# A change to a kernel

A Trainium2 kernel in raw Bass. Each change is traced through the code before it is run; then its result is given, and at the end why.

## The reference

~~~python
import numpy as np
import jax
import jax.numpy as jnp
def _softmax(x, axis=-1):
    return jax.nn.softmax(x, axis=axis)
def _gelu(x):
    return jax.nn.gelu(x, approximate=True)
def _silu(x):
    return jax.nn.silu(x)
def _sigmoid(x):
    return jax.nn.sigmoid(x)
def _layernorm(x, axis=-1, eps=1e-05):
    m = jnp.mean(x, axis=axis, keepdims=True)
    v = jnp.var(x, axis=axis, keepdims=True)
    return (x - m) / jnp.sqrt(v + eps)
def _scatter_add(tgt, idx, src, axis=0):
    return tgt.at[idx].add(src)
def _segment_sum(src, seg, n):
    return jax.ops.segment_sum(src, seg, n)
kernel_name = 'mk_gnn_resnorm_d2_gnn_r32_b1bfe8'
def setup_inputs(seed: int=0):
    np.random.seed(seed)
    _w = jnp.asarray
    def _rec_inputs():
        import jax
        import jax.numpy as jnp
        _gk = jax.random.key(seed)
        x = -0.0004402 + 1 * jax.random.normal(jax.random.fold_in(_gk, 1), (3125, 16), jnp.float32)
        src = jax.random.randint(jax.random.fold_in(_gk, 2), (100000,), 0, 3125, jnp.int32)
        dst = jnp.minimum((3125 * jax.random.uniform(jax.random.fold_in(_gk, 3), (100000,)) ** 2.0).astype(jnp.int32), 99999)
        _o = jnp.argsort(dst, stable=True)
        src = src[_o]
        dst = dst[_o]
        edge_attr_16 = -3.57403e-05 + 0.999761 * jax.random.normal(jax.random.fold_in(_gk, 12), (100000, 16), jnp.float32)
        return (x, src, dst, edge_attr_16)
    x, src, dst, edge_attr_16 = _rec_inputs()
    def _L0_gnn_setup():
        import jax, jax.numpy as jnp
        import numpy as np
        N_NODES = 30000
        N_EDGES = 9375
        IN_FEATS = 16
        OUT_FEATS = 16
        EDGE_DIM = 16
        key = jax.random.key(seed)
        ks = jax.random.split(key, 8)
        feat = jax.random.normal(ks[0], (N_NODES, IN_FEATS), dtype=jnp.float32)
        efeat = jax.random.normal(ks[1], (N_EDGES, EDGE_DIM), dtype=jnp.float32)
        W_msg = jax.random.normal(ks[2], (EDGE_DIM, IN_FEATS * OUT_FEATS), dtype=jnp.float32) * 0.1
        b_msg = jnp.zeros((IN_FEATS * OUT_FEATS,), dtype=jnp.float32)
        W_attn = jax.random.normal(ks[3], (EDGE_DIM, IN_FEATS * OUT_FEATS), dtype=jnp.float32) * 0.1
        b_attn = jnp.zeros((IN_FEATS * OUT_FEATS,), dtype=jnp.float32)
        src = jax.random.randint(ks[4], (N_EDGES,), 0, N_NODES, dtype=jnp.int32)
        dst = jax.random.randint(ks[5], (N_EDGES,), 0, N_NODES, dtype=jnp.int32)
        return {'feat': feat, 'efeat': efeat, 'W_msg': W_msg, 'b_msg': b_msg, 'W_attn': W_attn, 'b_attn': b_attn, 'src': src, 'dst': dst}
    _L0_gnn_all = _L0_gnn_setup()
    _L0_gnn_in = {k: v for k, v in _L0_gnn_all.items() if k in ('W_msg', 'b_msg', 'W_attn', 'b_attn')}
    del _L0_gnn_all
    def _L1_gnn_setup():
        import jax, jax.numpy as jnp
        import numpy as np
        N_NODES = 6250
        N_EDGES = 100000
        F_IN = 16
        N_CLASSES = 16
        def _gin_conv(x, src, dst, eps, wa, ba, wb, bb, n_nodes):
            agg = jax.ops.segment_sum(x[src], dst, num_segments=n_nodes)
            h = (1.0 + eps) * x + agg
            h = jax.nn.relu(h @ wa + ba) @ wb + bb
            return h
        key = jax.random.key(seed)
        ks = jax.random.split(key, 8)
        s = 1.0 / np.sqrt(F_IN)
        return {'x': jax.random.normal(ks[0], (N_NODES, F_IN), dtype=jnp.float32), 'edge_index': jax.random.randint(ks[1], (2, N_EDGES), 0, N_NODES, dtype=jnp.int32), 'eps1': jnp.zeros((), dtype=jnp.float32), 'w1a': jax.random.normal(ks[2], (F_IN, 16), dtype=jnp.float32) * s, 'b1a': jnp.zeros((16,), dtype=jnp.float32), 'w1b': jax.random.normal(ks[3], (16, 16), dtype=jnp.float32) * 0.25, 'b1b': jnp.zeros((16,), dtype=jnp.float32), 'eps2': jnp.zeros((), dtype=jnp.float32), 'w2a': jax.random.normal(ks[4], (16, N_CLASSES), dtype=jnp.float32) * 0.25, 'b2a': jnp.zeros((N_CLASSES,), dtype=jnp.float32), 'w2b': jax.random.normal(ks[5], (N_CLASSES, N_CLASSES), dtype=jnp.float32) * 0.25, 'b2b': jnp.zeros((N_CLASSES,), dtype=jnp.float32)}
    _L1_gnn_all = _L1_gnn_setup()
    _L1_gnn_in = {k: v for k, v in _L1_gnn_all.items() if k in ('eps1', 'w1a', 'b1a', 'w1b', 'b1b', 'eps2', 'w2a', 'b2a', 'w2b', 'b2b')}
    del _L1_gnn_all
    return {'x': x, 'src': src, 'dst': dst, 'edge_attr_16': edge_attr_16, 'L0_gnn_W_msg': _L0_gnn_in['W_msg'], 'L0_gnn_b_msg': _L0_gnn_in['b_msg'], 'L0_gnn_W_attn': _L0_gnn_in['W_attn'], 'L0_gnn_b_attn': _L0_gnn_in['b_attn'], 'L1_gnn_eps1': _L1_gnn_in['eps1'], 'L1_gnn_w1a': _L1_gnn_in['w1a'], 'L1_gnn_b1a': _L1_gnn_in['b1a'], 'L1_gnn_w1b': _L1_gnn_in['w1b'], 'L1_gnn_b1b': _L1_gnn_in['b1b'], 'L1_gnn_eps2': _L1_gnn_in['eps2'], 'L1_gnn_w2a': _L1_gnn_in['w2a'], 'L1_gnn_b2a': _L1_gnn_in['b2a'], 'L1_gnn_w2b': _L1_gnn_in['w2b'], 'L1_gnn_b2b': _L1_gnn_in['b2b']}
def reference(x, src, dst, edge_attr_16, L0_gnn_W_msg, L0_gnn_b_msg, L0_gnn_W_attn, L0_gnn_b_attn, L1_gnn_eps1, L1_gnn_w1a, L1_gnn_b1a, L1_gnn_w1b, L1_gnn_b1b, L1_gnn_eps2, L1_gnn_w2a, L1_gnn_b2a, L1_gnn_w2b, L1_gnn_b2b):
    import jax
    import jax.numpy as jnp
    def _L0_gnn_ref(feat, efeat, W_msg, b_msg, W_attn, b_attn, src, dst):
        import jax, jax.numpy as jnp
        import numpy as np
        N_NODES = 30000
        N_EDGES = 9375
        IN_FEATS = 16
        OUT_FEATS = 16
        EDGE_DIM = 16
        N, in_f = feat.shape
        E = efeat.shape[0]
        w_m = (efeat @ W_msg + b_msg).reshape(E, in_f, -1)
        w_a = (efeat @ W_attn + b_attn).reshape(E, in_f, -1)
        h_src = feat[src][:, :, None]
        e1 = w_m * h_src
        e2 = w_a * h_src
        seg_max = jax.ops.segment_max(e2, dst, num_segments=N)
        ex = jnp.exp(e2 - seg_max[dst])
        denom = jax.ops.segment_sum(ex, dst, num_segments=N)
        attn = ex / denom[dst]
        ft = jax.ops.segment_sum(e1 * attn, dst, num_segments=N)
        return ft.sum(axis=1)
    def _L1_gnn_ref(x, edge_index, eps1, w1a, b1a, w1b, b1b, eps2, w2a, b2a, w2b, b2b):
        import jax, jax.numpy as jnp
        import numpy as np
        N_NODES = 6250
        N_EDGES = 100000
        F_IN = 16
        N_CLASSES = 16
        def _gin_conv(x, src, dst, eps, wa, ba, wb, bb, n_nodes):
            agg = jax.ops.segment_sum(x[src], dst, num_segments=n_nodes)
            h = (1.0 + eps) * x + agg
            h = jax.nn.relu(h @ wa + ba) @ wb + bb
            return h
        src, dst = (edge_index[0], edge_index[1])
        n = x.shape[0]
        h = jax.nn.relu(_gin_conv(x, src, dst, eps1, w1a, b1a, w1b, b1b, n))
        h = _gin_conv(h, src, dst, eps2, w2a, b2a, w2b, b2b, n)
        return jax.nn.log_softmax(h, axis=1)
    edge_index = jnp.stack([src, dst])
    x = _layernorm(x + _L0_gnn_ref(x, edge_attr_16, L0_gnn_W_msg, L0_gnn_b_msg, L0_gnn_W_attn, L0_gnn_b_attn, src, dst), axis=-1)
    x = _layernorm(x + _L1_gnn_ref(x, edge_index, L1_gnn_eps1, L1_gnn_w1a, L1_gnn_b1a, L1_gnn_w1b, L1_gnn_b1b, L1_gnn_eps2, L1_gnn_w2a, L1_gnn_b2a, L1_gnn_w2b, L1_gnn_b2b), axis=-1)
    return x
_drawn_inputs = setup_inputs
def setup_inputs(seed=0):
    import zlib
    import numpy as np
    out = dict(_drawn_inputs(seed))
    spreads = {'L0_gnn_b_msg': (0.0, 0.1),
     'L0_gnn_b_attn': (0.0, 0.1),
     'L1_gnn_b1a': (0.0, 0.8),
     'L1_gnn_b1b': (0.0, 0.549),
     'L1_gnn_b2a': (0.0, 2.0),
     'L1_gnn_b2b': (0.0, 2.0)}
    factors = {}
    for name, (base, spread) in spreads.items():
        noise = np.random.default_rng([zlib.crc32(name.encode()), seed]).standard_normal(out[name].shape)
        drawn = base * np.exp(spread * noise) if base else spread * noise
        out[name] = jnp.asarray(drawn.astype(out[name].dtype))
    for name, factor in factors.items():
        out[name] = (out[name] * factor).astype(out[name].dtype)
    return out
~~~

## The kernel

This version passes the check below. Parts that the changes do not touch are left out, as marked.

~~~python
from contextlib import ExitStack
import concourse.bass as bass
from concourse import mybir
F32 = mybir.dt.float32
BF16 = mybir.dt.bfloat16
FP16 = mybir.dt.float16
I32 = mybir.dt.int32
ALU = mybir.AluOpType
ACT = mybir.ActivationFunctionType
AX = mybir.AxisListType
P = 128
N = 3125
E = 100000
F = 16
C = F * F
NT = -(-N // P)
NP = NT * P
G = 8
PAIRS = G // 2
GROUPS = (E + N * (G - 1)) // G
T = -(-GROUPS // (3 * P)) * 3
S = T * P
ROW = 100
KROWS = 100
SR = 256
SROWS = -(-E // SR)
STEPS = -(-(T + NT) // 4) * 4
WIN = 20
NW = NP // WIN
WG = 16
CW = WIN * NT
EU = 3
UNITS = -(-E // (EU * P))
RT = E // (EU * P) + NW
RC = -(-RT // P)
LOOPS = ((E // G) // (3 * P) + 1, T // 3)
JOINS = ((E // G // P + NT + 3) // 4, STEPS // 4)
CH = 3 * P
BIG = 1.0e30
FAR = 3.0e38
HBLK = G * P
NBLK = -(-E // HBLK)
HST = 5
HCH = 7
HPRE = 9
HSTEPS = 96
PREP = 8
PP = 125
PC = E // PP // PREP
EPS = 1e-5
EXACT = 256
BLOCKS = [(n0, min(512, NP - n0)) for n0 in range(0, NP, 512)]
NB = len(BLOCKS)
assert NBLK <= HSTEPS + 2 and HSTEPS <= 3 * LOOPS[0] and GROUPS <= S and PP * PC * PREP == E and NW % WG == 0 and NW * WIN == NP
def ge(eng, sema, value):
    if not isinstance(value, int) or value > 0:
        eng.wait_ge(sema, value)
def program(nc, x, src, dst, ef, w_msg, b_msg, w_att, b_att, gin, out):
    with ExitStack() as ctx:
        def sem(name):
            return ctx.enter_context(nc.semaphore(name))
        def sb(name, shape, dt, at=ctx):
            return at.enter_context(nc.sbuf_tensor(name, shape, dt))
        def dram(name, shape, dt):
            return nc.dram_tensor(name, shape, dt).ap()
        edge_rows = dram("edge_rows", (E + G, ROW), BF16)
        h_rows = dram("h_rows", (NBLK * HBLK, F), F32)
        dst_rows = dram("dst_rows", (SROWS + 1, SR), I32)
        src_rows = dram("src_rows", (SROWS + 1, SR), I32)
        start_row_d = dram("start_row_d", (NP + 8,), F32)
        g0_row_d = dram("g0_row_d", (NP,), F32)
        slot_row_d = dram("slot_row_d", (NP,), F32)
        group_table = dram("group_table", (S, 4), F32)
# ... lines 74 to 78 left out
        quad = ctx.enter_context(nc.psum_tensor("quad", [P, 4, 512], F32))
        bank = [quad[:, i, :] for i in range(4)] + [ctx.enter_context(nc.psum_tensor(f"bank{i}", [P, 512], F32)) for i in range(4, 8)]
# ... lines 81 to 95 left out
        h_stage = sb("h_stage", [P, HST, G, F], F32)
        setup = ExitStack()
        r_a = sb("r_a", [1, NP + 8], F32, setup)
        r_b = sb("r_b", [1, NP], F32, setup)
        r_c = sb("r_c", [1, NP], F32, setup)
        r_g = sb("r_g", [1, NP], F32, setup)
        r_i = sb("r_i", [1, NP], I32, setup)
        ef_in = sb("ef_in", [PP, 2, PC, F], F32, setup)
        resid = sb("resid", [PP, PC, F], F32, setup)
        rows = sb("rows", [PP, 2, PC, ROW], BF16, setup)
        node_id = sb("node_id", [P, NT], F32, setup)
        pads = sb("pads", [P, 512], F32, setup)
        pad_end = sb("pad_end", [1, 8], F32, setup)
        r_row = sb("r_row", [1, NW + 1], F32, setup)
        win_no = sb("win_no", [1, NW + 1], F32, setup)
        pads_i = sb("pads_i", [1, SR], I32, setup)
        found_r = sb("found_r", [P, NT], F32, setup)
        found_i = sb("found_i", [P, NT], I32, setup)
# ... lines 114 to 122 left out
        tables = ExitStack()
# ... lines 124 to 137 left out
        estf = sb("estf", [P, T], F32, tables)
        eslot = sb("eslot", [P, T, G], F32, tables)
        wf = sb("wf", [F + 1, F, 2, F], F32, tables)
        wh = sb("wh", [F + 1, 3, 2 * C], BF16, tables)
        wflag = sb("wflag", [1, F, 2, F], BF16, tables)
        kst = sb("kst", [1, STEPS], F32, tables)
        kcmp = sb("kcmp", [1, STEPS, NT], F32, tables)
        kwin = sb("kwin", [1, STEPS], F32, tables)
        tile_hot = sb("tile_hot", [T, STEPS], F32, tables)
        kt_i = sb("kt_i", [1, NT], I32, tables)
        kt_f = sb("kt_f", [1, NT], F32, tables)
        last_tile = sb("last_tile", [1, 1], F32, tables)
        past_win = sb("past_win", [P, RC, NW + 1], BF16, tables)
        iter_win = sb("iter_win", [P, RC], F32, tables)
        unit_f = sb("unit_f", [P, RC], F32, tables)
        unit_q = sb("unit_q", [P, RC, EU], F32, tables)
        unit_i = sb("unit_i", [P, RC, EU], I32, tables)
        er = sb("er", [P, 2, RC, EU * P], I32, tables)
        eh = sb("eh", [P, RC, EU * P], I32, tables)
        tables.close()
        setup.close()
        levels = ExitStack()
        mt = sb("mt", [P, 2, S], F32, levels)
        level1 = ExitStack()
        blk = sb("blk", [P, 3, G, ROW], BF16, level1)
        eft = sb("eft", [KROWS, 3, G, P], BF16, level1)
        hb = sb("hb", [P, 3, G, F], F32, level1)
        em = sb("em", [P, 3, G, F, 2, F], F32, level1)
        mx = sb("mx", [P, 2, F, F], F32, level1)
        spb = sb("spb", [P, 3, 3 * C], F32, level1)
        estc = sb("estc", [P, 3], I32, level1)
        est_i = sb("est_i", [P, T + 1], I32, level1)
        gate = sb("gate", [P, (T + 1) * G], BF16, level1)
# ... lines 171 to 247 left out
            "y_ready out_done zero_ready x_zero iters_bcast units_ready src_out left_made acc_zero tile_hot_ready step_owners left_ready "
            "left_or left_out left_past any_ready any_turned flag_ready zeros_out left_in left_ps left_kept "
            "sums_out extra_in agg_ready h_ready iotas_ready fetched").split()]
        ef_ld = [sem(f"ef_ld{i}") for i in range(2)]
        rows_out = [sem(f"rows_out{i}") for i in range(2)]
        blk_in = [sem(f"blk_in{i}") for i in range(3)]
        h_in = [sem(f"h_in{i}") for i in range(3)]
        spill_out = [sem(f"spill_out{i}") for i in range(3)]
        md_in = [sem(f"md_in{i}") for i in range(4)]
        src_ld = [sem(f"src_ld{i}") for i in range(2)]
        h_got = [sem(f"h_got{i}") for i in range(HST)]
        h_out = [sem(f"h_out{i}") for i in range(HST)]
        def blocks_by(t):
            return min(NBLK, HPRE + 89 * t // 96)
        def load_src(eng, c):
            n = min(HCH, E // HBLK - c * HCH)
            part = src[c * HCH * HBLK:(c * HCH + n) * HBLK].rearrange("(c p j) -> p c j", p=P, j=G)
            eng.dma_start(src_ring[:, c % 2, 0:n, :], part).then_inc(src_ld[c % 2], 16)
            if n < HCH:
                rest = E - (c * HCH + n) * HBLK
                eng.dma_start(src_ring[0:rest // G, c % 2, n, :], src[E - rest:E].rearrange("(p j) -> p j", j=G)).then_inc(src_ld[c % 2], 16)
        def scores(b, j, n):
            return em[:, b, j:j + n, :, 0, :].rearrange("p j i o -> p (j i) o")
        def messages(b, j, n):
            return em[:, b, j:j + n, :, 1, :].rearrange("p j i o -> p (j i) o")
        def loops(eng):
            return eng.value_load(counts[0:1, 0:1], min_val=LOOPS[0] - 3, max_val=LOOPS[1] - 3) + 3
        def joins(eng):
            return eng.value_load(counts[0:1, 1:2], min_val=JOINS[0] - 3, max_val=JOINS[1] - 3) + 3
        def dense_windows(eng):
            return eng.value_load(counts[0:1, 2:3], min_val=0, max_val=NW - 1) + 1
        def window_iters(engine, v):
            return nc.values_load_multi_w_load_instructions(win_iter[0:1, bass.ds(WG * v, WG + 1)], [engine], min_val=0,
                                                            max_val=RT)[1]
        block = ctx.enter_context(nc.Block())
        @block.sync
        def _(sp):
# ... lines 285 to 293 left out
            sp.dma_start(src_rows[0:SROWS - 1, :], src[0:(SROWS - 1) * SR].rearrange("(r c) -> r c", c=SR)).then_inc(src_out, 16)
            sp.dma_start(src_rows[SROWS - 1:SROWS, 0:last], src[(SROWS - 1) * SR:E].rearrange("(a c) -> a c", a=1)).then_inc(src_out, 16)
            sp.dma_start(src_rows[SROWS - 1:SROWS, last:SR], pads_i[0:1, 0:SR - last]).then_inc(src_out, 16)
            sp.dma_start(src_rows[SROWS:SROWS + 1, :], pads_i[0:1, :]).then_inc(src_out, 16)
            sp.dma_start(group_table.rearrange("(t p) k -> t (p k)", p=P), pads[0:T, 0:4 * P]).then_inc(x_out, 16)
            sp.dma_start(edge_rows[E:E + G, :].rearrange("(a e) r -> a (e r)", a=1),
                         pads[0:1, 0:G * ROW // 2].bitcast(BF16)).then_inc(x_out, 16)
            def keep_h(n):
                sp.wait_ge(h_got[n % HST], 16 * G * (n // HST + 1))
                sp.dma_start(h_rows[n * HBLK:(n + 1) * HBLK, :].rearrange("(p j) f -> p (j f)", p=P),
                             h_stage[:, n % HST, :, :].rearrange("p j f -> p (j f)")).then_inc(h_out[n % HST], 16)
                if n % HCH == HCH - 1 and n // HCH + 2 < NBLK // HCH:
                    load_src(sp, n // HCH + 2)
            sp.wait_ge(start_kept, 1)
            sp.dma_start(start_row_d[0:NP].rearrange("(t p) -> t p", p=P), start_t[:, :]).then_inc(start_out, 16)
            sp.dma_start(start_row_d[NP:NP + 8].rearrange("(a p) -> a p", a=1), pad_end[0:1, :]).then_inc(start_out, 16)
            sp.wait_ge(start_out, 32)
# ... lines 311 to 338 left out
            def spill(t, b):
                sp.wait_ge(sums_kept, t + 1)
                sp.dma_start(group_sums[bass.ds(t, 1)].rearrange("a p c -> p (a c)"), spb[:, b, :]).then_inc(spill_out[b], 16)
            for n in range(8, HPRE):
                keep_h(n)
# ... lines 344 to 358 left out
            def load(k, b):
                ge(sp, node_ps, k - 3)
                sp.nop(nofuse=True)
                tile = sp.value_load(step_tile[0:1, bass.ds(k, 1)], min_val=0, max_val=T - 1)
                sp.dma_start(md[:, b, :], group_sums[bass.ds(tile, 1)].rearrange("a p c -> p (a c)")).then_inc(md_in[b], 16)
# ... lines 364 to 411 left out
        def _(pool):
            done = [0]
            def link(ins):
                done[0] += 1
                ins.then_inc(pool_step, 1)
                pool.wait_ge(pool_step, done[0])
            def iota(t, pattern, channel=0):
                link(pool.iota(t, pattern, base=0, channel_multiplier=channel, allow_small_or_imprecise_dtypes=True))
# ... lines 420 to 435 left out
            def collect(n):
                k, c = n % HST, n // HCH
                if n % HCH == 0:
                    pool.wait_ge(src_ld[c % 2], 16 * (c // 2 + 1) if (c + 1) * HCH * HBLK <= E else 16 * (c // 2 + 2))
                ge(pool, h_out[k], 16 * (n // HST))
                for j in range(G):
                    pool.indirect_dma_start(h_stage[:, k, j, :], None, x,
                                            bass.IndirectOffsetOnAxis(ap=src_ring[:, c % 2, n % HCH, j:j + 1], axis=0)).then_inc(h_got[k], 16)
            pool.wait_ge(rows_found, 1)
            pool.wait_ge(pad_out, 64)
            for t in range(NT):
                pool.indirect_dma_start(srow[:, t, :], None, dst_rows,
                                        bass.IndirectOffsetOnAxis(ap=found_i[:, t:t + 1], axis=0)).then_inc(search_in, 16)
            for n in range(6):
                collect(n)
# ... lines 451 to 460 left out
            pool.wait_ge(scatter_ready, 1)
            pool.wait_ge(x_out, 32)
            for t in range(NT):
                pool.indirect_dma_start(group_table, bass.IndirectOffsetOnAxis(ap=slot_i[:, t:t + 1], axis=0),
# ... lines 465 to 467 left out
            for c in range(RC):
                for q in range(EU):
                    for k, ids in enumerate((src_rows, dst_rows)):
                        pool.indirect_dma_start(er[:, k, c, q * P:(q + 1) * P], None, ids.rearrange("r (h e) -> (r h) e", e=P),
                                                bass.IndirectOffsetOnAxis(ap=unit_i[:, c, q:q + 1], axis=0)).then_inc(er_in, 16)
            for n in range(6, HPRE):
                collect(n)
            pool.wait_ge(tables_ready, 1)
            base = done[0]
            def fetch(t, b, index, rows):
                ge(pool, rows_turned, t - 2)
                pool.nop(nofuse=True)
                pool.indirect_dma_start(blk[:, b, :, :].rearrange("p g r -> p (g r)"), None, edge_rows,
                                        bass.IndirectOffsetOnAxis(ap=index, axis=0)).then_inc(blk_in[b], 16)
                ge(pool, slot_scored, PAIRS * (t - 2))
                pool.nop(nofuse=True)
                pool.indirect_dma_start(hb[:, b, :, :].rearrange("p g f -> p (g f)"), None, h_rows[0:rows, :],
                                        bass.IndirectOffsetOnAxis(ap=index, axis=0)).then_inc(h_in[b], 16)
            def fetch_early(t):
                if t < NBLK:
                    pool.wait_ge(h_out[t % HST], 16 * (t // HST + 1))
                fetch(t, t % 3, est_i[:, t:t + 1], HBLK * (t + 1 if t < NBLK else NBLK))
            def fetch_late(t, b, i):
                pool.wait_ge(blk_in[b], 16 * i)
                pool.wait_ge(h_in[b], 16 * i)
                pool.nop(nofuse=True)
                pool.tensor_copy(estc[:, b:b + 1], est_i[:, bass.ds(t, 1)]).then_inc(pool_step, 1)
                pool.wait_ge(pool_step, base + t - HSTEPS)
                pool.nop(nofuse=True)
                fetch(t, b, estc[:, b:b + 1], HBLK * NBLK)
            fetch_early(0)
            for t in range(HSTEPS):
                fetch_early(t + 1)
                for n in range(blocks_by(t), blocks_by(t + 1)):
                    collect(n)
            n3 = loops(pool)
            n4 = joins(pool)
            pool.wait_ge(h_out[(NBLK - 1) % HST], 16 * ((NBLK - 1) // HST + 1))
            with pool.Fori(HSTEPS // 3, n3) as i:
                for b in range(3):
                    fetch_late(3 * i + b + 1, (b + 1) % 3, i if b < 2 else i + 1)
            pool.wait_ge(blk_in[0], 16 * n3 + 16)
            pool.wait_ge(h_in[0], 16 * n3 + 16)
            pool.nop(nofuse=True)
            pool.sem_inc(fetched, 1)
            pool.wait_ge(fence_in, 16)
            past = -(-(S + 1) * 2 // (8 * C)) + 1
            pool.memset(acc[:, past:NT + 1, :], 0.0).then_inc(acc_zero, 1)
            pool.wait_ge(scans_ready, 1)
            pool.memset(acc[:, 2:past, :], 0.0).then_inc(acc_zero, 1)
            pool.wait_ge(mc_done, 4 * n4)
            pool.nop(nofuse=True)
# ... lines 520 to 524 left out
        def _(pe):
# ... lines 526 to 537 left out
            pe.matmul(bank[6][:, 0:STEPS], ones_row[0:1, :], kwin[0:1, :], start=True, stop=True)
            pe.matmul(bank[6][:, STEPS:2 * STEPS], ones_row[0:1, :], kst[0:1, :], start=True, stop=True).then_inc(wk_bcast, 1)
            pe.wait_ge(carry_ready, 1)
            pe.transpose(bank[3][0:4, 0:T], carry[:, :], identf[0:T, 0:T]).then_inc(carry_turned, 1)
# ... lines 542 to 547 left out
            pe.wait_ge(tile_hot_ready, 1)
            pe.matmul(bank[6][:, 2 * STEPS:3 * STEPS], gs[:, 0, :], tile_hot[:, :], start=True, stop=True).then_inc(step_owners, 1)
            pe.wait_ge(er_ready, 1)
            for k in range(2):
# ... lines 552 to 558 left out
            def turn(t, b):
                pe.wait_ge(flag_done, t + 1)
                ge(pe, eft_done, t)
                for j in range(G):
                    mm = pe.transpose(turned[0:KROWS, j * P:(j + 1) * P], blk[:, b, j, 0:KROWS], identb[:, :])
                mm.then_inc(rows_turned, 1)
            def message(t, b, j):
                if j == 0:
                    pe.wait_ge(eft_done, t + 1)
                if j % 2 == 0:
                    ge(pe, slot_scored, PAIRS * t + j // 2 - 1)
                mm = pe.matmul(bank[j % 4][:, :], eft[:, b, j, :], wst[:, :], start=True, stop=True)
                if j % 2 == 1:
                    mm.then_inc(slot_product, 1)
            def total(t, b, j):
                if j == 0:
                    ge(pe, sums_kept, t)
                if j % 4 == 0:
                    pe.wait_ge(weighed, 2 * t + j // 4 + 1)
                mm = pe.matmul(bank[5][:, :], identf[:, :], em[:, b, j, :, :, :].rearrange("p i a o -> p (i a o)"),
                               start=(j == 0), stop=(j == G - 1))
                if j == G - 1:
                    mm.then_inc(sum_done, 1)
            def turn_max(t, b):
                pe.wait_ge(max_taken, 4 * t + 4)
                ge(pe, max_kept, t)
                for h in range(2):
                    mm = pe.transpose(bank[6][:, h * P:(h + 1) * P], spb[:, b, h * P:(h + 1) * P], identf[:, :])
                mm.then_inc(max_turned, 1)
            def step(t, b, before=3, left=3):
                def totals(*slots):
                    for j in slots:
                        if before >= 2:
                            total(t - 2, (b + 1) % 3, j)
                totals(0, 1, 2)
                if before >= 1:
                    turn_max(t - 1, (b + 2) % 3)
                totals(3)
                for j in (4, 5):
                    message(t, b, j)
                totals(4)
                for j in (6, 7):
                    message(t, b, j)
                totals(5)
                if left >= 2:
                    turn(t + 2, (b + 2) % 3)
                totals(6)
                for j in range(4):
                    if left >= 1:
                        message(t + 1, (b + 1) % 3, j)
                totals(7)
# ... lines 610 to 626 left out
            def turn_back(k, b):
                pe.wait_ge(mc_done, k + 1)
                ge(pe, sub_done, k - 3)
                for h in range(2):
                    mm = pe.transpose(bank[b][:, h * P:(h + 1) * P], mc[:, b, h, :], identf[:, :])
                mm.then_inc(node_max_turned, 1)
            def to_nodes(k, b):
                pe.wait_ge(wmul_done, k + 1)
                ge(pe, node_add, k - 3)
                pe.matmul(bank[4 + b][:, :], own_hot[:, b, :], md[:, b, C:3 * C], start=True, stop=True).then_inc(node_ps, 1)
            def join(k, b, more=True):
                if more:
                    turn_back(k + 2, (b + 2) % 4)
                to_nodes(k, b)
# ... lines 641 to 670 left out
            def left_products(c):
                with pe.If(some == 1):
                    hw = dense_windows(pe)
                    with pe.Fori(0, hw) as w:
                        pe.wait_ge(left_made, hw * c + w + 1)
                        for h in range(NT):
                            mm = pe.matmul(bank[6][0:3 * F, 0:WIN], xs[:, h, :, :].rearrange("p a f -> p (a f)"),
                                           left[:, :].rearrange("p (n h) -> p h n", h=NT)[:, h, :], start=(h == 0), stop=(h == NT - 1))
                        mm.then_inc(left_ps, 1)
            pe.wait_ge(win_ev, NW)
            pe.wait_ge(gin_in, 16 * 16)
            def neighbours(c, q):
                k, (n0, n) = c * NB + q, BLOCKS[q]
                ge(pe, xt_ev, k - 1)
                for t in range(n0 // P, (n0 + n) // P):
                    mm = pe.transpose(bank[k % 2][0:F, t * P - n0:t * P - n0 + P], (x1, hn)[c][:, t, :], identf[:, :])
                mm.then_inc(xt_ps, 1)
                ge(pe, conv_ev, k - 1)
                for h in range(NT):
                    mm = pe.matmul(bank[2 + k % 2][0:3 * F, 0:n], xs[:, h, :, :].rearrange("p a f -> p (a f)"), cnt[:, h, n0:n0 + n],
                                   start=(h == 0), stop=(h == NT - 1))
                mm.then_inc(conv_ps, 1)
            def map_first(c, q):
                k, (n0, n) = c * NB + q, BLOCKS[q]
                pe.wait_ge(conv_ev, k + 1)
                pe.wait_ge(agg_ready, k + 1)
                pe.wait_ge(xt_ev, k + 1)
                ge(pe, hid_ev, k - 1)
                pe.matmul(bank[4 + k % 2][0:F, 0:n], gw[:, c, :], agg[:, k % 2, 0:n], start=True, stop=False)
                pe.matmul(bank[4 + k % 2][0:F, 0:n], gwe[:, c, :], xt[:, k % 2, 0:n], start=False, stop=True).then_inc(hid_ps, 1)
            def map_second(c, q):
                k, (n0, n) = c * NB + q, BLOCKS[q]
                pe.wait_ge(hid_ev, k + 1)
                for t in range(n0 // P, (n0 + n) // P):
                    mm = pe.matmul(bank[7][:, t * F:(t + 1) * F], ut[:, k % 2, t * P - n0:(t + 1) * P - n0], gb[:, c, :],
                                   start=True, stop=True)
                mm.then_inc(map2, 1)
# ... lines 708 to 713 left out
                    if q >= 2:
                        map_second(c, q - 2)
                    if 1 <= q <= NB:
                        map_first(c, q - 1)
        @block.scalar
        def _(act):
            ef_v = ef.rearrange("(p c e) f -> p c (e f)", p=PP, c=PREP)
            rows_v = edge_rows[0:E, :].rearrange("(p c e) r -> p c (e r)", p=PP, c=PREP)
            for c in range(2):
                load_src(act, c)
            for c in range(2):
                act.dma_start(ef_in[:, c, :, :].rearrange("p e f -> p (e f)"), ef_v[:, c]).then_inc(ef_ld[c], 16)
            act.wait_ge(pre_fill, 2)
            def raise_rows(c):
                b = c % 2
                act.wait_ge(ef_ld[b], 16 * (c // 2 + 1))
                ge(act, rows_out[b], 16 * (c // 2))
                act.activation(rows[:, b, :, 0:3 * F].rearrange("p e (k f) -> p e k f", k=3),
                               ef_in[:, b, :, :].unsqueeze(2).to_broadcast([PP, PC, 3, F]), ACT.Copy).then_inc(rows_high, 1)
                act.wait_ge(rows_resid, c + 1)
                act.activation(rows[:, b, :, 3 * F:5 * F].rearrange("p e (k f) -> p e k f", k=2),
                               resid[:, :, :].unsqueeze(2).to_broadcast([PP, PC, 2, F]), ACT.Copy).then_inc(rows_mid, 1)
                if c + 2 < PREP:
                    act.wait_ge(rows_high, c + 1)
                    act.dma_start(ef_in[:, b, :, :].rearrange("p e f -> p (e f)"), ef_v[:, c + 2]).then_inc(ef_ld[b], 16)
                act.wait_ge(rows_done, c + 1)
                act.dma_start(rows_v[:, c], rows[:, b, :, :].rearrange("p e r -> p (e r)")).then_inc(rows_out[b], 16)
            for c in range(5):
                raise_rows(c)
            act.wait_ge(fill_ready, 3)
            act.dma_start(wf[0:F, :, 0, :], w_att.rearrange("k (i o) -> k i o", i=F)).then_inc(w_in, 16)
            act.dma_start(wf[0:F, :, 1, :], w_msg.rearrange("k (i o) -> k i o", i=F)).then_inc(w_in, 16)
            act.dma_start(wf[F:F + 1, :, 0, :], b_att.rearrange("(a i o) -> a i o", a=1, i=F)).then_inc(w_in, 16)
# ... lines 747 to 756 left out
            def flags(t, b, i):
                act.wait_ge(blk_in[b], 16 * (i + 1))
                act.nop(nofuse=True)
                act.activation(blk[:, b, :, KROWS - 1], gate[:, bass.ds(t * G, G)], ACT.Relu).then_inc(flag_done, 1)
            def keep_turned(t, b):
                act.wait_ge(rows_turned, t + 1)
                ge(act, slot_product, PAIRS * (t - 2))
                act.activation(eft[:, b, :, :].rearrange("p g e -> p (g e)"), turned[0:KROWS, :], ACT.Copy).then_inc(eft_done, 1)
            def exps(t, b):
                for q in range(2):
                    act.wait_ge(shifted, 2 * t + q + 1)
                    act.activation(scores(b, 4 * q, 4), scores(b, 4 * q, 4), ACT.Exp).then_inc(exp_done, 1)
            def keep_max(t, b):
                act.wait_ge(max_turned, t + 1)
                act.nop(nofuse=True)
                act.activation(mt[:, :, bass.ds(t * P, P)], bank[6][:, 0:2 * P].rearrange("p (h g) -> p h g", h=2),
                               ACT.Copy).then_inc(max_kept, 1)
            def keep_sums(t, b, i):
                act.wait_ge(sum_done, t + 1)
                ge(act, spill_out[b], 16 * i)
                act.activation(spb[:, b, C:3 * C], bank[5][:, :], ACT.Copy).then_inc(sums_kept, 1)
            def step(t, b, i, before=3, left=3):
                if left >= 2:
                    keep_turned(t + 2, (b + 2) % 3)
                if before >= 1:
                    keep_max(t - 1, (b + 2) % 3)
                if before >= 2:
                    keep_sums(t - 2, (b + 1) % 3, i - 1 if b < 2 else i)
                exps(t, b)
                if left >= 3:
                    flags(t + 3, b, i + 1)
# ... lines 788 to 804 left out
            def maxima(k, b):
                ge(act, node_max_turned, k - 3)
                act.nop(nofuse=True)
                tile = act.value_load(step_tile[0:1, bass.ds(k, 1)], min_val=0, max_val=T - 1)
                act.nop(nofuse=True)
                act.activation(mc[:, b, :, :], mt[:, :, bass.ds(tile * P, P)], ACT.Copy).then_inc(mc_done, 1)
            def factors(k, b):
                act.wait_ge(sub_done, k + 1)
                act.activation(md[:, b, 0:C], md[:, b, 0:C], ACT.Exp).then_inc(wexp_done, 1)
# ... lines 814 to 867 left out
        def _(dve):
            done = [0]
            def link(ins):
                done[0] += 1
                ins.then_inc(dve_step, 1)
                dve.wait_ge(dve_step, done[0])
            dve.wait_ge(const_ready, 4)
            dve.wait_ge(in_last, 16)
            dve.tensor_copy(rl_f[:, 0:SROWS], rl_i[:, :]).then_inc(last_ready, 1)
            dve.wait_ge(last_bcast, 1)
            link(dve.tensor_copy(rl_b[:, :], bank[0][:, 0:SROWS]))
            link(dve.tensor_tensor(less[:, :, :], rl_b[:, :].unsqueeze(1).to_broadcast([P, NT, SROWS]),
                                   node_id[:, :].unsqueeze(2).to_broadcast([P, NT, SROWS]), ALU.is_lt))
# ... lines 881 to 885 left out
            def split_rows(c):
                b = c % 2
                dve.wait_ge(rows_high, c + 1)
                ge(dve, rows_mid, c)
                ge(dve, rows_done, c)
                dve.tensor_tensor(resid[:, :, :], ef_in[:, b, :, :], rows[:, b, :, 0:F], ALU.subtract).then_inc(rows_resid, 1)
                dve.wait_ge(rows_mid, c + 1)
                dve.tensor_tensor(rows[:, b, :, 5 * F:6 * F], resid[:, :, :], rows[:, b, :, 3 * F:4 * F],
                                  ALU.subtract).then_inc(rows_done, 1)
# ... lines 895 to 1024 left out
            for c in range(2):
                dve.wait_ge(rows_out[c], 16 * PREP // 2)
            dve.sem_inc(tables_ready, 1)
            n3 = loops(dve)
            n4 = joins(dve)
            with dve.Fori(n3, T // 3 + 1) as i:
                for h in range(2):
                    dve.tensor_scalar(mt[:, h, bass.ds((i - 1) * CH, CH)], w500[:, 0:1].to_broadcast([P, CH]), 0.0, -BIG,
                                      ALU.mult, ALU.add)
            def score(t, b, q):
                dve.wait_ge(slot_product, PAIRS * t + q + 1)
                dve.tensor_tensor(em[:, b, 2 * q:2 * q + 2, :, :, :].rearrange("p j i a o -> p (j i) (a o)"),
                                  quad[:, 2 * q % 4:2 * q % 4 + 2, :].rearrange("p j (i c) -> p (j i) c", i=F),
                                  hb[:, b, 2 * q:2 * q + 2, :].rearrange("p j i -> p (j i)").unsqueeze(2).to_broadcast([P, 2 * F, 2 * F]),
                                  ALU.mult).then_inc(slot_scored, 1)
            def weigh(t, b, q):
                dve.wait_ge(exp_done, 2 * t + q + 1)
                dve.tensor_tensor(messages(b, 4 * q, 4), messages(b, 4 * q, 4), scores(b, 4 * q, 4), ALU.mult).then_inc(weighed, 1)
            def raise_empty(t, b, i):
                dve.wait_ge(h_in[b], 16 * (i + 1))
                dve.nop(nofuse=True)
                dve.tensor_tensor(hb[:, b, :, :], hb[:, b, :, :],
                                  gate[:, bass.ds(t * G, G)].unsqueeze(2).to_broadcast([P, G, F]), ALU.max).then_inc(h_ready, 1)
            def step(t, b, i, before=3):
                dve.wait_ge(h_ready, t + 1)
                ge(dve, sum_done, t - 2)
                for q in range(3):
                    score(t, b, q)
                halves = mx[:, :, :, :].rearrange("p j i o -> p (j i) o")
                dve.wait_ge(slot_scored, PAIRS * t + 2)
                dve.tensor_tensor(halves, scores(b, 0, 2), scores(b, 2, 2), ALU.max).then_inc(max_taken, 1)
                score(t, b, 3)
                for q in range(2):
                    if q == 1 and before >= 1:
                        weigh(t - 1, (b + 2) % 3, 0)
                    dve.wait_ge(slot_scored, PAIRS * t + 3 + q)
                    dve.wait_ge(max_taken, 4 * t + q + 1)
                    dve.tensor_tensor(halves, halves, scores(b, 4 + 2 * q, 2), ALU.max).then_inc(max_taken, 1)
                if before >= 1:
                    weigh(t - 1, (b + 2) % 3, 1)
                dve.wait_ge(max_taken, 4 * t + 3)
                ge(dve, max_turned, t - 2)
                ge(dve, spill_out[b], 16 * i)
                dve.tensor_tensor(spb[:, b, 0:C].rearrange("p (i o) -> p i o", i=F), mx[:, 0, :, :], mx[:, 1, :, :],
                                  ALU.max).then_inc(max_taken, 1)
                raise_empty(t + 1, (b + 1) % 3, i if b < 2 else i + 1)
                dve.wait_ge(max_taken, 4 * t + 4)
                for q in range(2):
                    slots = em[:, b, 4 * q:4 * q + 4, :, 0, :]
                    dve.tensor_tensor(slots, slots, spb[:, b, 0:C].rearrange("p (i o) -> p i o", i=F).unsqueeze(1)
                                      .to_broadcast([P, 4, F, F]), ALU.subtract).then_inc(shifted, 1)
            raise_empty(0, 0, 0)
            for t in range(3):
# ... lines 1078 to 1083 left out
            dve.wait_ge(fence_in, 16)
            dve.wait_ge(max_kept, 3 * n3)
            for h in range(2):
                dve.tensor_tensor_scan(mt[:, h, 0:CH], fence[:, 0:CH], mt[:, h, 0:CH], 0.0, ALU.add, ALU.max).then_inc(scan_done, 1)
# ... lines 1088 to 1101 left out
            def tile_factors(k, b, i):
                ge(dve, node_ps, k - 3)
                dve.nop(nofuse=True)
                dve.tensor_scalar(own_hot[:, b, :], iotaf[:, :], step_own[:, bass.ds(k, 1)], None,
                                  ALU.is_equal).then_inc(own_done, 1)
                dve.wait_ge(md_in[b], 16 * (i + 1))
                dve.wait_ge(node_max_turned, k + 1)
                dve.tensor_tensor(md[:, b, 0:C], md[:, b, 0:C], bank[b][:, 0:C], ALU.subtract).then_inc(sub_done, 1)
            def scale(k, b):
                dve.wait_ge(wexp_done, k + 1)
                dve.wait_ge(own_done, k + 1)
                sums = md[:, b, C:3 * C].rearrange("p (i a o) -> p i a o", i=F, a=2)
                dve.tensor_tensor(sums, sums, md[:, b, 0:C].rearrange("p (i o) -> p i o", i=F).unsqueeze(2)
                                  .to_broadcast([P, F, 2, F]), ALU.mult).then_inc(wmul_done, 1)
            def add_nodes(k, b):
                if isinstance(k, int) and k == 0:
                    dve.wait_ge(acc_zero, 3)
                win = dve.value_load(step_win[0:1, bass.ds(k, 1)], min_val=0, max_val=NT)
                dve.wait_ge(node_ps, k + 1)
                ge(dve, node_add, k)
                dve.nop(nofuse=True)
                node = acc[:, bass.ds(win, 1), :].rearrange("p a c -> p (a c)")
                dve.tensor_tensor(node, node, bank[4 + b][:, :], ALU.add).then_inc(node_add, 1)
            def join(k, b, i):
                tile_factors(k, b, i)
                if not isinstance(k, int) or k >= 1:
                    scale(k - 1, (b + 3) % 4)
                if not isinstance(k, int) or k >= 2:
                    add_nodes(k - 2, (b + 2) % 4)
# ... lines 1131 to 1156 left out
            def layernorm(result, v, square, n, ready):
                link(dve.tensor_reduce(st1[:, :], v[:, :, :], AX.X, ALU.add))
                link(dve.tensor_scalar(st1[:, :], st1[:, :], 1.0 / F, None, ALU.mult))
                link(dve.tensor_tensor(v[:, :, :], v[:, :, :], st1[:, :].unsqueeze(2).to_broadcast([P, NT, F]), ALU.subtract))
                link(dve.tensor_tensor(square[:, :, :], v[:, :, :], v[:, :, :], ALU.mult))
                link(dve.tensor_reduce(st1[:, :], square[:, :, :], AX.X, ALU.add))
                link(dve.tensor_scalar(st1[:, :], st1[:, :], 1.0 / F, EPS, ALU.mult, ALU.add))
                dve.sem_inc(ln_var, 1)
                dve.wait_ge(ln_sd, n)
                link(dve.reciprocal(st2[:, :], st2[:, :]))
                link(dve.tensor_tensor(result[:, :, :], v[:, :, :], st2[:, :].unsqueeze(2).to_broadcast([P, NT, F]), ALU.mult))
                dve.sem_inc(ready, 1)
# ... lines 1169 to 1240 left out
def kernel(**inputs):
# ... lines 1242 to 1246 left out
    for name, value in inputs.items():
# ... lines 1248 to 1251 left out
        a[name] = nc.dram_tensor(f"in_{name}", v.shape, mybir.dt.from_np(v.dtype), kind="ExternalInput").ap()
    out = nc.dram_tensor("out_0", (N, F), F32, kind="ExternalOutput").ap()
# ... lines 1254 to 1259 left out
~~~

## The check

Each version is built for the chip and then run in the instruction-level simulator with its race detector on. The run must end, and the outputs must be finite and agree with the reference within bounds. A version can fail by a data race, a semaphore race, a deadlock, NaN or inf, wrong values, a read of memory that it has not written, or a refusal by the build. The simulator fills memory that was never written with NaN and refuses most reads of bytes that still belong to an earlier tile. The race detector takes semaphore waits and drains, with what follows from them, as order. Queue order serves between TensorE's matmuls and transposes, except in the row-tile case below; on another engine it does not order a compute instruction's write after an earlier compute instruction's read, whatever the distance. It also counts as data races, when nothing orders them, two engines on one PSUM bank and 32-partition quadrant, reads included; two matmuls from different row tiles of one tiling mode into one bank and quadrant; and two Pool instructions in which different Q7 cores both read or both write the same 16 partitions, the cores being counted from each operand's start partition. A wait on an engine's compute instruction covers its earlier compute instructions. Most reads of SBUF or PSUM bytes last written under another tensor's name are refused, padding included.

## Change 1, to the kernel above

~~~diff
--- before.py
+++ after.py
@@ -20,7 +20,8 @@
 GROUPS = (E + N * (G - 1)) // G
 T = -(-GROUPS // (3 * P)) * 3
 S = T * P
-ROW = 100
+ROW = 132
+H0 = 100
 KROWS = 100
 SR = 256
 SROWS = -(-E // SR)
@@ -64,7 +65,6 @@
         def dram(name, shape, dt):
             return nc.dram_tensor(name, shape, dt).ap()
         edge_rows = dram("edge_rows", (E + G, ROW), BF16)
-        h_rows = dram("h_rows", (NBLK * HBLK, F), F32)
         dst_rows = dram("dst_rows", (SROWS + 1, SR), I32)
         src_rows = dram("src_rows", (SROWS + 1, SR), I32)
         start_row_d = dram("start_row_d", (NP + 8,), F32)
@@ -104,7 +104,7 @@
         resid = sb("resid", [PP, PC, F], F32, setup)
         rows = sb("rows", [PP, 2, PC, ROW], BF16, setup)
         node_id = sb("node_id", [P, NT], F32, setup)
-        pads = sb("pads", [P, 512], F32, setup)
+        pads = sb("pads", [P, G * ROW // 2], F32, setup)
         pad_end = sb("pad_end", [1, 8], F32, setup)
         r_row = sb("r_row", [1, NW + 1], F32, setup)
         win_no = sb("win_no", [1, NW + 1], F32, setup)
@@ -141,7 +141,6 @@
         wh = sb("wh", [F + 1, 3, 2 * C], BF16, tables)
         wflag = sb("wflag", [1, F, 2, F], BF16, tables)
         kst = sb("kst", [1, STEPS], F32, tables)
-        kcmp = sb("kcmp", [1, STEPS, NT], F32, tables)
         kwin = sb("kwin", [1, STEPS], F32, tables)
         tile_hot = sb("tile_hot", [T, STEPS], F32, tables)
         kt_i = sb("kt_i", [1, NT], I32, tables)
@@ -153,6 +152,9 @@
         unit_q = sb("unit_q", [P, RC, EU], F32, tables)
         unit_i = sb("unit_i", [P, RC, EU], I32, tables)
         er = sb("er", [P, 2, RC, EU * P], I32, tables)
+        compare = ExitStack()
+        kcmp = sb("kcmp", [1, STEPS, NT], F32, compare)
+        compare.close()
         eh = sb("eh", [P, RC, EU * P], I32, tables)
         tables.close()
         setup.close()
@@ -161,7 +163,6 @@
         level1 = ExitStack()
         blk = sb("blk", [P, 3, G, ROW], BF16, level1)
         eft = sb("eft", [KROWS, 3, G, P], BF16, level1)
-        hb = sb("hb", [P, 3, G, F], F32, level1)
         em = sb("em", [P, 3, G, F, 2, F], F32, level1)
         mx = sb("mx", [P, 2, F, F], F32, level1)
         spb = sb("spb", [P, 3, 3 * C], F32, level1)
@@ -251,7 +252,6 @@
         ef_ld = [sem(f"ef_ld{i}") for i in range(2)]
         rows_out = [sem(f"rows_out{i}") for i in range(2)]
         blk_in = [sem(f"blk_in{i}") for i in range(3)]
-        h_in = [sem(f"h_in{i}") for i in range(3)]
         spill_out = [sem(f"spill_out{i}") for i in range(3)]
         md_in = [sem(f"md_in{i}") for i in range(4)]
         src_ld = [sem(f"src_ld{i}") for i in range(2)]
@@ -266,6 +266,8 @@
             if n < HCH:
                 rest = E - (c * HCH + n) * HBLK
                 eng.dma_start(src_ring[0:rest // G, c % 2, n, :], src[E - rest:E].rearrange("(p j) -> p j", j=G)).then_inc(src_ld[c % 2], 16)
+        def sources(b, j, n):
+            return blk[:, b, j:j + n, H0:ROW].bitcast(F32)
         def scores(b, j, n):
             return em[:, b, j:j + n, :, 0, :].rearrange("p j i o -> p (j i) o")
         def messages(b, j, n):
@@ -300,8 +302,12 @@
                          pads[0:1, 0:G * ROW // 2].bitcast(BF16)).then_inc(x_out, 16)
             def keep_h(n):
                 sp.wait_ge(h_got[n % HST], 16 * G * (n // HST + 1))
-                sp.dma_start(h_rows[n * HBLK:(n + 1) * HBLK, :].rearrange("(p j) f -> p (j f)", p=P),
-                             h_stage[:, n % HST, :, :].rearrange("p j f -> p (j f)")).then_inc(h_out[n % HST], 16)
+                first, past = n * HBLK, min((n + 1) * HBLK, E)
+                for c in range(first * PREP // E, (past - 1) * PREP // E + 1):
+                    sp.wait_ge(rows_out[c % 2], 16 * (c // 2 + 1))
+                with nc.allow_non_contiguous_dma(reason="the 16 numbers of a source at the end of each edge's row"):
+                    sp.dma_start(edge_rows[first:past, H0:ROW].rearrange("(p j) f -> p j f", j=G),
+                                 h_stage[0:(past - first) // G, n % HST, :, :].bitcast(BF16)).then_inc(h_out[n % HST], 16)
                 if n % HCH == HCH - 1 and n // HCH + 2 < NBLK // HCH:
                     load_src(sp, n // HCH + 2)
             sp.wait_ge(start_kept, 1)
@@ -474,27 +480,23 @@
                 collect(n)
             pool.wait_ge(tables_ready, 1)
             base = done[0]
-            def fetch(t, b, index, rows):
+            def fetch(t, b, index, past):
                 ge(pool, rows_turned, t - 2)
-                pool.nop(nofuse=True)
-                pool.indirect_dma_start(blk[:, b, :, :].rearrange("p g r -> p (g r)"), None, edge_rows,
-                                        bass.IndirectOffsetOnAxis(ap=index, axis=0)).then_inc(blk_in[b], 16)
                 ge(pool, slot_scored, PAIRS * (t - 2))
                 pool.nop(nofuse=True)
-                pool.indirect_dma_start(hb[:, b, :, :].rearrange("p g f -> p (g f)"), None, h_rows[0:rows, :],
-                                        bass.IndirectOffsetOnAxis(ap=index, axis=0)).then_inc(h_in[b], 16)
+                pool.indirect_dma_start(blk[:, b, :, :].rearrange("p g r -> p (g r)"), None, edge_rows[0:past, :],
+                                        bass.IndirectOffsetOnAxis(ap=index, axis=0)).then_inc(blk_in[b], 16)
             def fetch_early(t):
                 if t < NBLK:
                     pool.wait_ge(h_out[t % HST], 16 * (t // HST + 1))
-                fetch(t, t % 3, est_i[:, t:t + 1], HBLK * (t + 1 if t < NBLK else NBLK))
+                fetch(t, t % 3, est_i[:, t:t + 1], HBLK * (t + 1) if t < NBLK - 1 else E + G)
             def fetch_late(t, b, i):
                 pool.wait_ge(blk_in[b], 16 * i)
-                pool.wait_ge(h_in[b], 16 * i)
                 pool.nop(nofuse=True)
                 pool.tensor_copy(estc[:, b:b + 1], est_i[:, bass.ds(t, 1)]).then_inc(pool_step, 1)
                 pool.wait_ge(pool_step, base + t - HSTEPS)
                 pool.nop(nofuse=True)
-                fetch(t, b, estc[:, b:b + 1], HBLK * NBLK)
+                fetch(t, b, estc[:, b:b + 1], E + G)
             fetch_early(0)
             for t in range(HSTEPS):
                 fetch_early(t + 1)
@@ -507,7 +509,6 @@
                 for b in range(3):
                     fetch_late(3 * i + b + 1, (b + 1) % 3, i if b < 2 else i + 1)
             pool.wait_ge(blk_in[0], 16 * n3 + 16)
-            pool.wait_ge(h_in[0], 16 * n3 + 16)
             pool.nop(nofuse=True)
             pool.sem_inc(fetched, 1)
             pool.wait_ge(fence_in, 16)
@@ -717,13 +718,13 @@
                         map_first(c, q - 1)
         @block.scalar
         def _(act):
-            ef_v = ef.rearrange("(p c e) f -> p c (e f)", p=PP, c=PREP)
-            rows_v = edge_rows[0:E, :].rearrange("(p c e) r -> p c (e r)", p=PP, c=PREP)
+            ef_v = ef.rearrange("(c p e) f -> p c (e f)", p=PP, c=PREP)
+            rows_v = edge_rows[0:E, :].rearrange("(c p e) r -> p c (e r)", p=PP, c=PREP)
             for c in range(2):
                 load_src(act, c)
             for c in range(2):
                 act.dma_start(ef_in[:, c, :, :].rearrange("p e f -> p (e f)"), ef_v[:, c]).then_inc(ef_ld[c], 16)
-            act.wait_ge(pre_fill, 2)
+            act.wait_ge(pre_fill, 3)
             def raise_rows(c):
                 b = c % 2
                 act.wait_ge(ef_ld[b], 16 * (c // 2 + 1))
@@ -871,6 +872,7 @@
                 done[0] += 1
                 ins.then_inc(dve_step, 1)
                 dve.wait_ge(dve_step, done[0])
+            dve.memset(rows[:, :, :, H0:ROW], 0.0).then_inc(pre_fill, 1)
             dve.wait_ge(const_ready, 4)
             dve.wait_ge(in_last, 16)
             dve.tensor_copy(rl_f[:, 0:SROWS], rl_i[:, :]).then_inc(last_ready, 1)
@@ -1033,17 +1035,17 @@
                                       ALU.mult, ALU.add)
             def score(t, b, q):
                 dve.wait_ge(slot_product, PAIRS * t + q + 1)
-                dve.tensor_tensor(em[:, b, 2 * q:2 * q + 2, :, :, :].rearrange("p j i a o -> p (j i) (a o)"),
-                                  quad[:, 2 * q % 4:2 * q % 4 + 2, :].rearrange("p j (i c) -> p (j i) c", i=F),
-                                  hb[:, b, 2 * q:2 * q + 2, :].rearrange("p j i -> p (j i)").unsqueeze(2).to_broadcast([P, 2 * F, 2 * F]),
+                dve.tensor_tensor(em[:, b, 2 * q:2 * q + 2, :, :, :].rearrange("p j i a o -> p j i (a o)"),
+                                  quad[:, 2 * q % 4:2 * q % 4 + 2, :].rearrange("p j (i c) -> p j i c", i=F),
+                                  sources(b, 2 * q, 2).unsqueeze(3).to_broadcast([P, 2, F, 2 * F]),
                                   ALU.mult).then_inc(slot_scored, 1)
             def weigh(t, b, q):
                 dve.wait_ge(exp_done, 2 * t + q + 1)
                 dve.tensor_tensor(messages(b, 4 * q, 4), messages(b, 4 * q, 4), scores(b, 4 * q, 4), ALU.mult).then_inc(weighed, 1)
             def raise_empty(t, b, i):
-                dve.wait_ge(h_in[b], 16 * (i + 1))
+                dve.wait_ge(blk_in[b], 16 * (i + 1))
                 dve.nop(nofuse=True)
-                dve.tensor_tensor(hb[:, b, :, :], hb[:, b, :, :],
+                dve.tensor_tensor(sources(b, 0, G), sources(b, 0, G),
                                   gate[:, bass.ds(t * G, G)].unsqueeze(2).to_broadcast([P, G, F]), ALU.max).then_inc(h_ready, 1)
             def step(t, b, i, before=3):
                 dve.wait_ge(h_ready, t + 1)
~~~

### Trace

1. Hunks in order.
- `ROW` goes from 100 to 132, and `H0 = 100` is added.
- `h_rows`, `hb` and `h_in` are removed.
- `pads` becomes 528 floats wide.
- `kcmp` moves into a short stack after `er`, so `eh` reuses its bytes.
- `sources` views `blk[..., H0:ROW]` as F32.
- `keep_h` waits on `rows_out` and writes `edge_rows[:, H0:ROW]`.
- `fetch` issues one DMA into `blk` after both `rows_turned` and `slot_scored`.
- `ef_v` and `rows_v` become chunk-major.
- ACT waits `pre_fill` 3, and DVE adds a memset of `rows[..., H0:ROW]`.
- `score` and `raise_empty` read `sources`; `raise_empty` waits `blk_in`.

2. Shapes. PC = 100000/125/8 = 100, and NBLK = 98. A row has 132 bf16, or 264 bytes, and H0 starts at byte 200. Both are multiples of 4, so the F32 view is element-aligned, and 32 bf16 hold 16 floats. The pad DMA takes 8*132/2 = 528 floats, the new width of `pads`. The line that fills `pads` is left out.

3. Chunk order. With `"(c p e) f -> p c (e f)"`, chunk c holds edges 12500c to 12500c+12499 in both `ef_v` and `rows_v`. Each partition holds 100 consecutive edges, so input and output still pair. `keep_h(0)` waits for chunk 0. `keep_h(12)` covers 12288 to 13311, giving c = 0 and 1. `keep_h(97)` covers 99328 to 99999, c = 7, and waits `rows_out[1]` at 64. Could another increment meet these waits? Chunk c+2's store follows `ge(act, rows_out[b], 16 * (c // 2))`, so each buffer's increments are ordered.

4. Do the two writes of one row's tail race? The ACT store writes all 132 columns, zeros in the tail. SP issues the source store only after the full completion count of every overlapping chunk. That is the order the Trainium skill's page "DMA: Bandwidth & Descriptors" asks for between DMAs. In the last block (100000-99328)/8 = 84 partitions; source and destination are both [84, 8, 32]. Pad rows E to E+7 are separate.

5. Could SP's new wait deadlock? Chunks 0 to 4 are raised by ACT near its start. They need `pre_fill` 3 and DVE's `split_rows`, whose calls are left out. The `keep_h` calls for blocks 0 to 7 are left out as well; blocks 0 to 8 need only chunk 0. No printed line makes chunk 0 depend on SP after a `keep_h`. By the time Pool goes on to blocks from 9, `tables_ready` has followed `rows_out` 64 on both buffers.

6. The added memset: `dve.memset(rows[:, :, :, H0:ROW], 0.0).then_inc(pre_fill, 1)` is DVE's first printed work. ACT's `wait_ge(pre_fill, 3)` needs all three increments, if the left-out setup gives two. Does a left-out memset reach to `ROW` and overlap this one? Those lines are unseen. The printed code names the flag column by `KROWS`, so no overlap is shown.

7. Fetch against concurrent `keep_h` stores, t = 0, 50, 96. `fetch_early(t)` waits for block t, and Pool has already waited for blocks 0 to t-1. The read region is `edge_rows[0:HBLK * (t + 1)]`: 1024, 52224 and 99328 rows. Stores of later blocks lie beyond it. Slot s starts at edge 8s or less, so 8 rows from slot 12415 end by 99328. At least 12500 groups exist, so all slots of tiles 0 to 96 are real. The late loop first waits for block 97; with blocks 0 to 96 already waited, every tail is written. A padding index E would read E to E+7, inside `E + G`, and Pool waited `x_out` 32.

8. Reuse of `blk`. For t = 3, buffer 0 needs `rows_turned` 1 and `slot_scored` 4, which is tile 0 turned and all four of its scores finished. Tile 0's flag write precedes its turn by `flag_done`. Its `raise_empty` precedes its scores by `h_ready`. For t = 50 the values are 48 and 192, tile 47. All users of the old tile are covered.

9. Does moving the DMA behind `slot_scored` close a cycle? At PE step t, `turn(t+2)` needs fetch t+2, hence scores of tile t-1. Those need messages of t-1, the last of them issued in step t-1 before `turn(t+1)`. ACT's `flags(t+3)` needs tile t scored; the preceding `exps(t)` needs that already. DVE's `raise_empty(t+1)` needs tile t-2 scored, which is earlier in its queue. No cycle appears. The prologue lines are partly left out, but fetches 0 to 2 have no positive wait.

10. Neighbours inside one `blk` row. ACT writes column 99, PE reads 0 to 99, and DVE reads and writes 100 to 131. DVE's bytes are disjoint from those of ACT and PE. Both ACT and DVE wait `blk_in[b]` at `16 * (i + 1)`. Fetch t+3 follows `rows_turned`, so a later increment cannot satisfy an earlier wait. With `h_in` gone, its waits in `fetch_late`, the drain and `raise_empty` are gone or replaced.

11. Operands. `score` has three free dimensions, [2, 16, 32], for output, PSUM input and broadcast source. `scale` already has three, and one input only is in PSUM, as the page "PSUM — Partial Sum Buffer" requires. `raise_empty` has [8, 16] on each side. In slot order, j selects the same edge in `quad` and in `sources`.

12. Space and aliasing. `blk` gains 3*8*32*2 = 1536 bytes, exactly what `hb` gave up, so `em` and later names in level1 stay put. `rows` gains 12800 and `pads` 64. `kcmp` takes 148*25*4 = 14800 and `eh` 6144, now overlapped. The eh-phase end falls by about 1,950 bytes; the kcmp-phase end rises by about 6,700. The total cannot be formed, as tensors are left out.

13. Is `kcmp` dead when `eh` is written? The uses of both are left out. PE broadcasts `kwin` before it waits `er_ready`, which fits `kcmp` coming first. The enlarged `rows` lies further under `blk` and `eft`. Their first writes follow `tables_ready`, which follows `rows_out` 64 on both buffers.

14. Weighing. No printed line gives a fault. The remaining doubts are the left-out fill of `rows`, the `kcmp` and `eh` order, and space at the `kcmp` peak. The riskiest new access is the `blk` fetch that reads `edge_rows` while SP still stores tails of later blocks. The bound `HBLK * (t + 1)` with the wait on `h_out[t % HST]` closes it. The forecast is a pass, with a data race or a build refusal as the likeliest alternatives.

Verdict before the run: it passes the check (chance of passing: 73 in 100).

### Result

The version produced NaN or inf.

~~~text
NonfiniteError: h_stage has 56 nan elements, 0.1708984375%
~~~

## Trying a fix

The message counts 56 NaN in `h_stage`, 0.1708984375% of the elements read. That gives 32768, or 128*8*32: one full block as `keep_h` views it through `.bitcast(BF16)`. Each of its 16384 floats becomes two bf16 elements. A finite float's low half can have all eight exponent bits set and a nonzero fraction; for evenly spread bits 254 of 65536 patterns do, about 64 in 16384. The change's bf16 store sets this off. `fetch` would meet the same patterns when reading `edge_rows` as bf16. A repair must move the sources as F32 in both places without altering bytes. Declaring `edge_rows` F32 does so: in each bf16 pair, the high half supplies the float's exponent, so finite pairs stay finite. The row store and pad store need the matching view.

~~~diff
--- before.py
+++ after.py
@@ -65,5 +65,5 @@
         def dram(name, shape, dt):
             return nc.dram_tensor(name, shape, dt).ap()
-        edge_rows = dram("edge_rows", (E + G, ROW), BF16)
+        edge_rows = dram("edge_rows", (E + G, ROW // 2), F32)
         dst_rows = dram("dst_rows", (SROWS + 1, SR), I32)
         src_rows = dram("src_rows", (SROWS + 1, SR), I32)
@@ -300,5 +300,5 @@
             sp.dma_start(group_table.rearrange("(t p) k -> t (p k)", p=P), pads[0:T, 0:4 * P]).then_inc(x_out, 16)
             sp.dma_start(edge_rows[E:E + G, :].rearrange("(a e) r -> a (e r)", a=1),
-                         pads[0:1, 0:G * ROW // 2].bitcast(BF16)).then_inc(x_out, 16)
+                         pads[0:1, 0:G * ROW // 2]).then_inc(x_out, 16)
             def keep_h(n):
                 sp.wait_ge(h_got[n % HST], 16 * G * (n // HST + 1))
@@ -307,6 +307,6 @@
                     sp.wait_ge(rows_out[c % 2], 16 * (c // 2 + 1))
                 with nc.allow_non_contiguous_dma(reason="the 16 numbers of a source at the end of each edge's row"):
-                    sp.dma_start(edge_rows[first:past, H0:ROW].rearrange("(p j) f -> p j f", j=G),
-                                 h_stage[0:(past - first) // G, n % HST, :, :].bitcast(BF16)).then_inc(h_out[n % HST], 16)
+                    sp.dma_start(edge_rows[first:past, H0 // 2:ROW // 2].rearrange("(p j) f -> p j f", j=G),
+                                 h_stage[0:(past - first) // G, n % HST, :, :]).then_inc(h_out[n % HST], 16)
                 if n % HCH == HCH - 1 and n // HCH + 2 < NBLK // HCH:
                     load_src(sp, n // HCH + 2)
@@ -485,5 +485,5 @@
                 ge(pool, slot_scored, PAIRS * (t - 2))
                 pool.nop(nofuse=True)
-                pool.indirect_dma_start(blk[:, b, :, :].rearrange("p g r -> p (g r)"), None, edge_rows[0:past, :],
+                pool.indirect_dma_start(blk[:, b, :, :].rearrange("p g r -> p (g r)").bitcast(F32), None, edge_rows[0:past, :],
                                         bass.IndirectOffsetOnAxis(ap=index, axis=0)).then_inc(blk_in[b], 16)
             def fetch_early(t):
@@ -739,5 +739,5 @@
                     act.dma_start(ef_in[:, b, :, :].rearrange("p e f -> p (e f)"), ef_v[:, c + 2]).then_inc(ef_ld[b], 16)
                 act.wait_ge(rows_done, c + 1)
-                act.dma_start(rows_v[:, c], rows[:, b, :, :].rearrange("p e r -> p (e r)")).then_inc(rows_out[b], 16)
+                act.dma_start(rows_v[:, c], rows[:, b, :, :].rearrange("p e r -> p (e r)").bitcast(F32)).then_inc(rows_out[b], 16)
             for c in range(5):
                 raise_rows(c)
~~~

All four printed transfers of `edge_rows` now have F32 on both sides. The counts agree: 16 floats per tail, 66 per row, 528 per fetched group and 6600 per partition of a row store. Row pitch stays 264 bytes, so indices and the `blk` layout are unchanged. The risks are a left-out use expecting bf16 and a later race or numerical fault that the early stop hid. The direct byte correspondence makes a pass more likely than not. Chance of passing: 77 in 100.

The patched version passed the check.

The pass confirms the patched version as a whole in the simulator; it was not run on a chip. The patch only quiets the check: it moves the same bytes to the same places, under a dtype in which they are finite. No wait, overlap or part of the change is given up. One wording goes too far: "A repair must move the sources as F32", since an I32 view would move the same bytes. No further printed transfer of `edge_rows` needs mending.

## Why change 1 failed

The deciding rule comes from the check and the message: NaN or inf in the source that a DMA reads fails, judged in the dtype of the access. Before the change `h_stage` went as F32 into the F32 `h_rows`, so no float was split.

A chip should not be harmed by the failing version: both sides of its store are BF16, so no cast occurs, and the Trainium skill's page "DMA: Bandwidth & Descriptors" gives memcpy as the default operation. `sources` reads the floats back whole.

On a chip. Only the checker objects to this; by the code and the pages no harm to the result on a chip follows (not run).

The trace in hindsight. Step 4 stopped short: "source and destination are both [84, 8, 32]" is true but compares shapes only. It took the `.bitcast(BF16)` on `h_stage` as harmless and never asked what float bytes look like as bf16. Step 2 considered only the opposite view, bf16 storage read as F32, and closed on alignment. Step 7 treated the fetch as a matter of order, although it carries the same tails through BF16 `edge_rows` and `blk`.

The printed lines sufficed: `h_stage` is F32, the gathered `x` is normally distributed, and the stated check lists NaN or inf among its failures. Step 14's "No printed line gives a fault" was false for this check, since the diff prints the bitcast store in `keep_h`, and its likeliest alternatives left out NaN. It also named the wrong riskiest access: the patched version passed with the order of the fetch unchanged, while the dtype of the store had to change. Step 9's "fetches 0 to 2 have no positive wait" is true only of the two `ge` waits in `fetch`: `fetch_early` first waits for `h_out[t % HST]` at 16. The failure did not come from there. The recounted sizes in steps 7 and 12 stand.

To carry over. When a change moves data under another float dtype by bitcast, check each DMA's dtype against a checker that looks for NaN or inf. Here the low halves of finite F32 numbers include bf16 NaN patterns, even though a same-dtype copy keeps the bytes.
